# Layer-norm inverse standard deviation in `attend_in_order`: from ScalarE square root plus VectorE reciprocal to ScalarE logarithm and exponential

A Trainium2 kernel in raw Bass, reviewed for correctness before it was run.

## The reference

~~~python
import numpy as np
import jax
import jax.numpy as jnp
def _softmax(x, axis=-1):
    return jax.nn.softmax(x, axis=axis)
def _gelu(x):
    return jax.nn.gelu(x, approximate=True)
def _silu(x):
    return jax.nn.silu(x)
def _sigmoid(x):
    return jax.nn.sigmoid(x)
def _layernorm(x, axis=-1, eps=1e-05):
    m = jnp.mean(x, axis=axis, keepdims=True)
    v = jnp.var(x, axis=axis, keepdims=True)
    return (x - m) / jnp.sqrt(v + eps)
def _scatter_add(tgt, idx, src, axis=0):
    return tgt.at[idx].add(src)
def _segment_sum(src, seg, n):
    return jax.ops.segment_sum(src, seg, n)
kernel_name = 'mk_gnn_resnorm_d2_gnn_r8_756aa2'
def setup_inputs(seed: int=0):
    np.random.seed(seed)
    _w = jnp.asarray
    def _rec_inputs():
        import jax
        import jax.numpy as jnp
        _gk = jax.random.key(seed)
        x = -0.0001126 + 1 * jax.random.normal(jax.random.fold_in(_gk, 1), (12500, 256), jnp.float32)
        _s = jax.random.randint(jax.random.fold_in(_gk, 2), (100000,), 0, 12500, jnp.int32)
        _d = jax.random.randint(jax.random.fold_in(_gk, 3), (100000,), 0, 12500, jnp.int32)
        _loop = jnp.arange(12500, dtype=jnp.int32)
        src = jnp.concatenate([_s, _d, _loop])
        dst = jnp.concatenate([_d, _s, _loop])
        _o = jnp.argsort(dst, stable=True)
        src = src[_o]
        dst = dst[_o]
        edge_attr_4 = 0.00117183 + 1.0004 * jax.random.normal(jax.random.fold_in(_gk, 12), (212500, 4), jnp.float32)
        edge_attr_8 = -0.000615933 + 0.999959 * jax.random.normal(jax.random.fold_in(_gk, 13), (212500, 8), jnp.float32)
        node_vec1 = jax.random.uniform(jax.random.fold_in(_gk, 15), (12500, 1), jnp.float32, 0.0, 1)
        return (x, src, dst, edge_attr_4, edge_attr_8, node_vec1)
    x, src, dst, edge_attr_4, edge_attr_8, node_vec1 = _rec_inputs()
    def _L0_gnn_setup():
        import jax, jax.numpy as jnp
        import numpy as np
        import math
        N = 3750
        E = 75000
        MUL = 64
        NES = 8
        FCN = 64
        NUM_NEIGHBORS = 20.0
        SILU_NORM = 1.679
        INV_SQRT3 = 1.0 / math.sqrt(3.0)
        def _split(x):
            return (x[:, :MUL], x[:, MUL:].reshape(-1, MUL, 3))
        key = jax.random.key(seed)
        ks = jax.random.split(key, 16)
        inp = {'node_input': jax.random.normal(ks[0], (N, 4 * MUL), jnp.float32), 'node_attr': jnp.ones((N, 1), jnp.float32), 'edge_src': jax.random.randint(ks[1], (E,), 0, N), 'edge_dst': jax.random.randint(ks[2], (E,), 0, N), 'edge_attr': jax.random.normal(ks[3], (E, 4), jnp.float32), 'edge_scalars': jax.random.normal(ks[4], (E, NES), jnp.float32), 'sc_w0': jax.random.normal(ks[5], (MUL, MUL), jnp.float32), 'sc_w1': jax.random.normal(ks[6], (MUL, MUL), jnp.float32), 'lin1_w0': jax.random.normal(ks[7], (MUL, MUL), jnp.float32), 'lin1_w1': jax.random.normal(ks[8], (MUL, MUL), jnp.float32), 'fc_w1': jax.random.normal(ks[9], (NES, FCN), jnp.float32), 'fc_w2': jax.random.normal(ks[10], (FCN, 4 * MUL), jnp.float32), 'lin2_w00': jax.random.normal(ks[11], (MUL, MUL), jnp.float32), 'lin2_w01': jax.random.normal(ks[12], (MUL, MUL), jnp.float32), 'lin2_w10': jax.random.normal(ks[13], (MUL, MUL), jnp.float32), 'lin2_w11': jax.random.normal(ks[14], (MUL, MUL), jnp.float32)}
        return inp
    _L0_gnn_all = _L0_gnn_setup()
    _L0_gnn_in = {k: v for k, v in _L0_gnn_all.items() if k in ('sc_w0', 'sc_w1', 'lin1_w0', 'lin1_w1', 'fc_w1', 'fc_w2', 'lin2_w00', 'lin2_w01', 'lin2_w10', 'lin2_w11')}
    del _L0_gnn_all
    def _L1_gnn_setup():
        import jax, jax.numpy as jnp
        import numpy as np
        N_NODES = 6250
        N_EDGES = 100000
        IN_CH = 256
        HEADS = 8
        HEAD_DIM = 32
        NEG_SLOPE = 0.2
        LN_EPS = 1e-05
        SOFTMAX_EPS = 1e-16
        key = jax.random.key(seed)
        k1, k2, k3, k4 = jax.random.split(key, 4)
        x = jax.random.normal(k1, (N_NODES, IN_CH), dtype=jnp.float32)
        edge_index = jax.random.randint(k2, (2, N_EDGES), 0, N_NODES, dtype=jnp.int64)
        lin_w = jax.random.normal(k3, (IN_CH, HEADS * HEAD_DIM), dtype=jnp.float32) * (1.0 / np.sqrt(IN_CH))
        att = jax.random.normal(k4, (HEADS, 2 * HEAD_DIM), dtype=jnp.float32) * 0.1
        ln_w = jnp.ones((HEADS * HEAD_DIM,), dtype=jnp.float32)
        ln_b = jnp.zeros((HEADS * HEAD_DIM,), dtype=jnp.float32)
        return {'x': x, 'edge_index': edge_index, 'lin_w': lin_w, 'att': att, 'ln_w': ln_w, 'ln_b': ln_b}
    _L1_gnn_all = _L1_gnn_setup()
    _L1_gnn_in = {k: v for k, v in _L1_gnn_all.items() if k in ('lin_w', 'att', 'ln_w', 'ln_b')}
    del _L1_gnn_all
    return {'x': x, 'src': src, 'dst': dst, 'edge_attr_4': edge_attr_4, 'edge_attr_8': edge_attr_8, 'node_vec1': node_vec1, 'L0_gnn_sc_w0': _L0_gnn_in['sc_w0'], 'L0_gnn_sc_w1': _L0_gnn_in['sc_w1'], 'L0_gnn_lin1_w0': _L0_gnn_in['lin1_w0'], 'L0_gnn_lin1_w1': _L0_gnn_in['lin1_w1'], 'L0_gnn_fc_w1': _L0_gnn_in['fc_w1'], 'L0_gnn_fc_w2': _L0_gnn_in['fc_w2'], 'L0_gnn_lin2_w00': _L0_gnn_in['lin2_w00'], 'L0_gnn_lin2_w01': _L0_gnn_in['lin2_w01'], 'L0_gnn_lin2_w10': _L0_gnn_in['lin2_w10'], 'L0_gnn_lin2_w11': _L0_gnn_in['lin2_w11'], 'L1_gnn_lin_w': _L1_gnn_in['lin_w'], 'L1_gnn_att': _L1_gnn_in['att'], 'L1_gnn_ln_w': _L1_gnn_in['ln_w'], 'L1_gnn_ln_b': _L1_gnn_in['ln_b']}
def reference(x, src, dst, edge_attr_4, edge_attr_8, node_vec1, L0_gnn_sc_w0, L0_gnn_sc_w1, L0_gnn_lin1_w0, L0_gnn_lin1_w1, L0_gnn_fc_w1, L0_gnn_fc_w2, L0_gnn_lin2_w00, L0_gnn_lin2_w01, L0_gnn_lin2_w10, L0_gnn_lin2_w11, L1_gnn_lin_w, L1_gnn_att, L1_gnn_ln_w, L1_gnn_ln_b):
    import jax
    import jax.numpy as jnp
    def _L0_gnn_ref(node_input, node_attr, edge_src, edge_dst, edge_attr, edge_scalars, sc_w0, sc_w1, lin1_w0, lin1_w1, fc_w1, fc_w2, lin2_w00, lin2_w01, lin2_w10, lin2_w11):
        import jax, jax.numpy as jnp
        import numpy as np
        import math
        N = 3750
        E = 75000
        MUL = 64
        NES = 8
        FCN = 64
        NUM_NEIGHBORS = 20.0
        SILU_NORM = 1.679
        INV_SQRT3 = 1.0 / math.sqrt(3.0)
        def _split(x):
            return (x[:, :MUL], x[:, MUL:].reshape(-1, MUL, 3))
        n = node_input.shape[0]
        inv_mul = 1.0 / math.sqrt(MUL)
        x0, x1 = _split(node_input)
        a = node_attr
        s0 = x0 @ sc_w0 * a * inv_mul
        s1 = jnp.einsum('nuc,uv->nvc', x1, sc_w1) * a[:, :, None] * inv_mul
        y0 = x0 @ lin1_w0 * a * inv_mul
        y1 = jnp.einsum('nuc,uv->nvc', x1, lin1_w1) * a[:, :, None] * inv_mul
        h = jax.nn.silu(edge_scalars @ fc_w1 * (1.0 / math.sqrt(NES))) * SILU_NORM
        w = h @ fc_w2 * (1.0 / math.sqrt(FCN))
        w_a, w_b, w_c, w_d = (w[:, :MUL], w[:, MUL:2 * MUL], w[:, 2 * MUL:3 * MUL], w[:, 3 * MUL:])
        xg0 = y0[edge_src]
        xg1 = y1[edge_src]
        ea0 = edge_attr[:, :1]
        ea1 = edge_attr[:, 1:4]
        mid0 = w_a * xg0 * ea0
        mid1 = w_b * jnp.einsum('euc,ec->eu', xg1, ea1) * INV_SQRT3
        mid2 = (w_c * xg0)[:, :, None] * ea1[:, None, :]
        mid3 = (w_d * ea0)[:, :, None] * xg1
        mids = jnp.concatenate([mid0, mid1, mid2.reshape(-1, 3 * MUL), mid3.reshape(-1, 3 * MUL)], axis=1)
        agg = jax.ops.segment_sum(mids, edge_dst, num_segments=n)
        agg = agg * (1.0 / math.sqrt(NUM_NEIGHBORS))
        z0a = agg[:, :MUL]
        z0b = agg[:, MUL:2 * MUL]
        z1a = agg[:, 2 * MUL:5 * MUL].reshape(n, MUL, 3)
        z1b = agg[:, 5 * MUL:].reshape(n, MUL, 3)
        inv2 = 1.0 / math.sqrt(2 * MUL)
        o0 = (z0a @ lin2_w00 + z0b @ lin2_w01) * a * inv2
        o1 = (jnp.einsum('nuc,uv->nvc', z1a, lin2_w10) + jnp.einsum('nuc,uv->nvc', z1b, lin2_w11)) * a[:, :, None] * inv2
        c_s = math.sin(math.pi / 8.0)
        c_x = math.cos(math.pi / 8.0)
        out0 = c_s * s0 + c_x * o0
        out1 = c_s * s1 + c_x * o1
        return jnp.concatenate([out0, out1.reshape(n, 3 * MUL)], axis=1)
    def _L1_gnn_ref(x, edge_index, lin_w, att, ln_w, ln_b):
        import jax, jax.numpy as jnp
        import numpy as np
        N_NODES = 6250
        N_EDGES = 100000
        IN_CH = 256
        HEADS = 8
        HEAD_DIM = 32
        NEG_SLOPE = 0.2
        LN_EPS = 1e-05
        SOFTMAX_EPS = 1e-16
        N = x.shape[0]
        src, dst = (edge_index[0], edge_index[1])
        xp = (x @ lin_w).reshape(N, HEADS, HEAD_DIM)
        att_i, att_j = (att[:, :HEAD_DIM], att[:, HEAD_DIM:])
        a_i = jnp.einsum('nhc,hc->nh', xp, att_i)
        a_j = jnp.einsum('nhc,hc->nh', xp, att_j)
        alpha = a_i[dst] + a_j[src]
        alpha = jnp.where(alpha >= 0, alpha, NEG_SLOPE * alpha)
        amax = jax.ops.segment_max(alpha, dst, num_segments=N)
        amax = jnp.where(jnp.isfinite(amax), amax, 0.0)
        ex = jnp.exp(alpha - amax[dst])
        denom = jax.ops.segment_sum(ex, dst, num_segments=N)
        alpha = ex / (denom[dst] + SOFTMAX_EPS)
        msg = xp[src] * alpha[:, :, None]
        out = jax.ops.segment_sum(msg, dst, num_segments=N)
        out = out.reshape(N, HEADS * HEAD_DIM)
        mu = out.mean(axis=-1, keepdims=True)
        var = ((out - mu) ** 2).mean(axis=-1, keepdims=True)
        out = (out - mu) * jax.lax.rsqrt(var + LN_EPS) * ln_w + ln_b
        out = jax.nn.elu(out)
        return out + x
    edge_index = jnp.stack([src, dst])
    x = _layernorm(x + _L0_gnn_ref(x, node_vec1, src, dst, edge_attr_4, edge_attr_8, L0_gnn_sc_w0, L0_gnn_sc_w1, L0_gnn_lin1_w0, L0_gnn_lin1_w1, L0_gnn_fc_w1, L0_gnn_fc_w2, L0_gnn_lin2_w00, L0_gnn_lin2_w01, L0_gnn_lin2_w10, L0_gnn_lin2_w11), axis=-1)
    x = _layernorm(x + _L1_gnn_ref(x, edge_index, L1_gnn_lin_w, L1_gnn_att, L1_gnn_ln_w, L1_gnn_ln_b), axis=-1)
    return x
_drawn_inputs = setup_inputs
def setup_inputs(seed=0):
    import zlib
    import numpy as np
    out = dict(_drawn_inputs(seed))
    spreads = {'L1_gnn_ln_w': (1.0, 0.2), 'L1_gnn_ln_b': (0.0, 0.1)}
    factors = {}
    for name, (base, spread) in spreads.items():
        noise = np.random.default_rng([zlib.crc32(name.encode()), seed]).standard_normal(out[name].shape)
        drawn = base * np.exp(spread * noise) if base else spread * noise
        out[name] = jnp.asarray(drawn.astype(out[name].dtype))
    for name, factor in factors.items():
        out[name] = (out[name] * factor).astype(out[name].dtype)
    return out
~~~

## The kernel before

This version passed the check below.

Parts that the change does not touch are left out, as marked.

~~~python
import math
from contextlib import ExitStack
import concourse.bass as bass
from concourse import mybir
from concourse.alu_op_type import AluOpType as ALU
F32 = mybir.dt.float32
I32 = mybir.dt.int32
ACT = mybir.ActivationFunctionType
AX = mybir.AxisListType.X
P = 128
NODES = 12500
EDGES = 212500
FEAT = 256
MUL = 64
SCALARS = 8
HEADS = 8
HEAD_DIM = FEAT // HEADS
BATCH = 7
BATCHES = 2 * math.ceil(NODES / P / BATCH / 2)
NODE_TILES = BATCHES * BATCH
NODES_PAD = NODE_TILES * P
TILES = 14
HALF = TILES // 2
GROUP = TILES * P
GROUPS = 2 * math.ceil(EDGES / GROUP / 2)
EDGES_PAD = GROUPS * GROUP
PER_ROW = EDGES_PAD // P
WINDOW = 128
TABLE = NODES_PAD + WINDOW
ROUNDS = math.ceil(NODES_PAD / WINDOW)
ROUND_BLOCK = 14
BANKS = 4
AHEAD = 3
TURN = 4
SUB_TURN = 3
RUN = 3
SUB = RUN * P
ROWS = 32
GROUP_SUBS = 4
SUB_TILES = GROUP_SUBS * RUN
SUB_GROUPS = math.ceil(EDGES / (GROUP_SUBS * SUB))
SUBS = SUB_GROUPS * GROUP_SUBS
FULL_SUBS = math.ceil(EDGES / SUB)
TURN_SUBS = SUB_TURN * GROUP_SUBS
SUB_TURNS = math.ceil(SUB_GROUPS / SUB_TURN)
NODE_PAIR = 2 * P
NODE_PAIRS = NODES_PAD // NODE_PAIR
LOOP_PAIRS = SUB_TURNS - 2
TAIL_PAIRS = NODE_PAIRS - LOOP_PAIRS
SUM_WIDE = 10 * MUL
SUB_META = 6 * GROUP_SUBS * RUN
ATT_GROUPS = math.ceil(EDGES / GROUP)
HIDDEN_AT, COPY_AT, ADD_AT = 7, 1, 4
NEG = -1e30
SILU_NORM = 1.679
LN_EPS = 1e-5
SOFTMAX_EPS = 1e-16
NEG_SLOPE = 0.2
C_S = math.sin(math.pi / 8.0)
C_X = math.cos(math.pi / 8.0)
CONV_SCALE = C_X / math.sqrt(20.0) / math.sqrt(2 * MUL)
SELF_SCALE = C_S / math.sqrt(MUL)
# ... lines 63 to 82 left out
class Phase:
# ... lines 84 to 92 left out
    def sb(self, name, shape, dt=F32):
        return self.stack.enter_context(self.nc.sbuf_tensor(f"{self.name}_{name}", shape, dt))
    def ps(self, name, shape, dt=F32):
        return self.stack.enter_context(self.nc.psum_tensor(f"{self.name}_{name}", shape, dt))
    def sem(self, name):
        owner = self if self.kept is None else self.kept
        s = owner.stack.enter_context(self.nc.semaphore(f"{self.name}_{name}"))
# ... lines 100 to 115 left out
def project_sources(nc, io, c, y, att):
    DEEP = 4
    with Phase(nc, "lin1") as ph:
# ... lines 119 to 129 left out
        NODE_WEIGHTS = 14 + 2 * HEADS
# ... lines 131 to 141 left out
        with nc.Block(no_gpsimd_drain=True) as block:
# ... lines 143 to 169 left out
            def _(dve):
                nc.vector.memset(w[:], 0.0).then_inc(zeroed, 1)
                nc.vector.memset(c["one_row"][:], 1.0).then_inc(made, 1)
                nc.vector.memset(c["ln_eps"][:], LN_EPS).then_inc(made, 1)
                dve.wait_ge(loaded, 96)
                nc.vector.memset(c["first_dst"][:, 0:1], 0).then_inc(made, 1)
# ... lines 176 to 297 left out
            def _(act):
                act.wait_ge(factored, 1)
                for s in range(BATCHES):
                    if s >= DEEP:
                        act.wait_ge(y_out[s % DEEP], 16 * (s // DEEP))
                    for k in range(BATCH):
                        act.wait_ge(product, BATCH * s + k + 1)
                        nc.scalar.activation(yb[:, s % DEEP, k], acc[k][:, 0:FEAT], ACT.Copy,
                                             scale=c["factor8"][:, BATCH * s + k:BATCH * s + k + 1]).then_inc(scaled, 1)
                act.wait_ge(att_w_done, 1)
                nc.scalar.activation(c["w_proj"][:, :, FEAT:],
# ... lines 309 to 369 left out
def convolve_edges(nc, io, c, y, sums):
    with Phase(nc, "conv") as ph:
# ... lines 372 to 409 left out
        with Phase(nc, "conv_r") as rs:
# ... lines 411 to 418 left out
            def one_round():
                place()
                with nc.Block() as block:
# ... lines 422 to 514 left out
                    def _(act):
                        def silu(g, b, first):
# ... lines 517 to 521 left out
                            for q in range(2):
                                a = nc.scalar.activation(flat[:, q * half:(q + 1) * half], psum_h[q][:, 0:half],
                                                         ACT.Silu, scale=1.0 / math.sqrt(SCALARS))
                            a.then_inc(silu_done, 1)
                        def copy_out(g, b, first):
# ... lines 527 to 530 left out
                        def pair(i, first, last):
                            if first:
                                silu(0, 0, True)
                            for b in range(2):
                                g = 2 * i + b
                                for k in range(TILES):
# ... lines 537 to 542 left out
                                    nc.scalar.activation(mids[:, s, 0:4], raw[:, s, 0:4], ACT.Copy,
                                                         scale=ea[:, b, 4 * k:4 * k + 1]).then_inc(ad_done, 1)
                            if last:
                                copy_out(GROUPS - 1, 1, False)
# ... lines 547 to 619 left out
def convolve_in_order(nc, io, c, y, sums, x1, xpa, att, kept):
    PAIRS = SUB_TILES // 2
    HALF_PAIRS = PAIRS // 2
    DEPTH = SUB_TILES
    LEAD = 10
    with Phase(nc, "sub", kept) as ph:
# ... lines 626 to 649 left out
        stats = ph.sb("stats", [P, 2, 6])
        mean_var = ph.sb("mean_var", [P, 2, 2])
        std = ph.sb("std", [P, 2])
        rstd = ph.sb("rstd", [P, 2])
        out = ph.sb("out", [P, 2, 2, FEAT])
        out_t = ph.sb("out_t", [P, 2, 2, P])
# ... lines 656 to 679 left out
        stat_done, aggr_done = ph.sem("stat_done"), ph.sem("aggr_done")
        std_done, rstd_done, out_done = ph.sem("std_done"), ph.sem("rstd_done"), ph.sem("out_done")
        t_done, t_copied, p_done, p_copied = ph.sem("t_done"), ph.sem("t_copied"), ph.sem("p_done"), ph.sem("p_copied")
        pair_xt_dram = io["pair_x_t"].rearrange("(c f) n -> f c n", c=2)
        LAST_SUBS = FULL_SUBS - GROUP_SUBS * (SUB_GROUPS - 1)
        LAST_TILES = LAST_SUBS * RUN
# ... lines 686 to 701 left out
        with nc.Block(no_gpsimd_drain=True) as block:
# ... lines 703 to 977 left out
            def _(act):
                def silu(g, b, q, early):
# ... lines 980 to 982 left out
                    nc.scalar.activation(ht[:, b, q * HALF_PAIRS:(q + 1) * HALF_PAIRS].rearrange("f u p -> f (u p)"),
                                         psum_h[:, 0:HALF_PAIRS * P], ACT.Silu, scale=1.0 / math.sqrt(SCALARS))\
                        .then_inc(silu_done, 1)
                def copy_out(g, b, i, s):
# ... lines 987 to 993 left out
                def take_sums(n, j, bank, first):
# ... lines 995 to 997 left out
                    nc.scalar.activation(rows_t[:, j].rearrange("p q n -> p (q n)"), bank[:], ACT.Copy)\
                        .then_inc(turned_copied, 1)
                def root(n):
                    act.wait_ge(aggr_done, n + 1)
                    nc.scalar.activation(std[:], mean_var[:, :, 1], ACT.Sqrt, bias=c["ln_eps"][:]).then_inc(std_done, 1)
                def take_normed(n, bank, first):
                    act.wait_ge(t_done, n + 1)
# ... lines 1005 to 1015 left out
                def turn(i):
# ... lines 1017 to 1021 left out
                    for b in range(SUB_TURN):
# ... lines 1023 to 1044 left out
                        if b == 2 and sums_pair(i):
                            root(i - 1)
                in_subs(act, turn)
                for e in range(TAIL_PAIRS + 1):
# ... lines 1049 to 1056 left out
                    if e < TAIL_PAIRS:
                        root(tail[e][0])
                    if e + 1 < TAIL_PAIRS:
                        for j in range(2):
                            take_sums(tail[e + 1][0], j, psum_w[:, j], False)
            @block.vector
            def _(dve):
# ... lines 1064 to 1140 left out
                def moments(n):
# ... lines 1142 to 1145 left out
                    for j in range(2):
                        last = nc.vector.bn_aggr(mean_var[:, j], stats[:, j])
                    last.then_inc(aggr_done, 1)
                def normalise(n, buf, past, first):
                    dve.wait_ge(std_done, n + 1)
                    nc.vector.reciprocal(rstd[:], std[:]).then_inc(rstd_done, 1)
                    if past is not None:
                        dve.wait_ge(x1_out[buf], 16 * past)
                    if not first:
                        dve.wait_ge(t_done, n)
                    dve.wait_ge(rstd_done, n + 1)
                    for j in range(2):
                        last = nc.vector.tensor_scalar(out[:, buf, j], pre[:, j], mean_var[:, j, 0:1], rstd[:, j:j + 1],
                                                       ALU.subtract, ALU.mult)
                    last.then_inc(out_done, 1)
# ... lines 1161 to 1202 left out
def end_convolution(nc, io, c, sums, x1, xpa, att, chunks, kept=None):
    loads = 3
    OUT_AT = 5
    TURN = OUT_AT + 1
    TURNED = 4
    PAIR = 2 * BATCH
    with Phase(nc, f"mid{chunks}", kept) as ph:
# ... lines 1210 to 1224 left out
        stats = ph.sb("stats", [P, 2, BATCH, 6])
        mean_var = ph.sb("mean_var", [P, 2, BATCH, 2])
        std = ph.sb("std", [P, 2, BATCH])
        rstd = ph.sb("rstd", [P, 2, BATCH])
        out = ph.sb("out", [P, 2, BATCH, FEAT])
        out_t = ph.sb("out_t", [P, 2, 2, P])
# ... lines 1231 to 1243 left out
        stat_done, aggr_done = ph.sem("stat_done"), ph.sem("aggr_done")
        std_done, rstd_done, out_done = ph.sem("std_done"), ph.sem("rstd_done"), ph.sem("out_done")
        t_done, t_copied, p_done, p_copied = ph.sem("t_done"), ph.sem("t_copied"), ph.sem("p_done"), ph.sem("p_copied")
        att_done = ph.sem("att_done")
# ... lines 1248 to 1301 left out
        with nc.Block(no_gpsimd_drain=chunks == 5) as block:
# ... lines 1303 to 1397 left out
            def _(act):
                def pair(i, first, last):
                    def step(t, n, exists):
# ... lines 1401 to 1405 left out
                        if exists(4):
                            b, j = place_of(n - 4)
                            act.wait_ge(aggr_done, t - 3)
                            nc.scalar.activation(std[:, b, j:j + 1], mean_var[:, b, j, 1:2], ACT.Sqrt,
                                                 bias=c["ln_eps"][:]).then_inc(std_done, 1)
                        if exists(TURN):
                            r = (n - TURN) % 2
# ... lines 1413 to 1429 left out
            def _(dve):
                def fold(b, j, i, n, free):
                    if j == 0:
                        dve.wait_ge(x_in[b], 16 * loads * (i + 1))
                    if free:
                        dve.wait_ge(s_turned, PAIR * i + BATCH * b + j - 1)
                    f = fold_rows[:, n % 2]
# ... lines 1437 to 1439 left out
                def pair(i, first, last):
                    if chunks == 5 and first:
                        fold(0, 0, 0, 0, False)
                    def step(t, n, exists):
# ... lines 1444 to 1461 left out
                        if exists(3):
                            b, j = place_of(n - 3)
                            wait_alone(dve, stat_done, t - 2)
                            nc.vector.bn_aggr(mean_var[:, b, j], stats[:, b, j]).then_inc(aggr_done, 1)
                        if exists(OUT_AT):
                            b, j = place_of(n - OUT_AT)
                            dve.wait_ge(std_done, t - OUT_AT + 1)
                            nc.vector.reciprocal(rstd[:, b, j:j + 1], std[:, b, j:j + 1]).then_inc(rstd_done, 1)
                            dve.wait_ge(rstd_done, t - OUT_AT + 1)
                            if exists(OUT_AT + PAIR):
                                if j == 0:
                                    dve.wait_ge(stored[b], 16 * (i + (n - OUT_AT) // PAIR))
                                dve.wait_ge(t_done, t - OUT_AT - PAIR + 1)
                            nc.vector.tensor_scalar(out[:, b, j], pre[:, b, j], mean_var[:, b, j, 0:1],
                                                    rstd[:, b, j:j + 1], ALU.subtract, ALU.mult).then_inc(out_done, 1)
                    steps(i, first, last, step)
                in_pairs(dve, BATCHES, pair, 2)
# ... lines 1479 to 1616 left out
def attend_edges(nc, io, c, xpa, att, scores, sums):
    with Phase(nc, "att") as ph:
# ... lines 1619 to 1640 left out
        def one_round():
            place()
            with nc.Block() as block:
# ... lines 1644 to 1724 left out
                def _(act):
# ... lines 1726 to 1733 left out
                    def exponent(g, b, i, first):
# ... lines 1735 to 1737 left out
                        if not first:
                            act.wait_ge(agg_done, TILES * (g - 1))
                        nc.scalar.activation(xg[:, b, :, FEAT:], below[:], ACT.Exp).then_inc(prob_done, 1)
                    def copy_out(g, b, first):
                        act.wait_ge(agg_done, TILES * (g + 1))
# ... lines 1743 to 1809 left out
def attend_in_order(nc, io, c, xpa, att, x1, out_dram, kept):
    LINE = TILES + 2
    WIDE = FEAT + HEADS
    QUARTS = math.ceil(TILES / 4)
    PARTS = ((0, 4), (4, 8), (8, 11), (11, 14))
    with Phase(nc, "ord", kept) as ph:
# ... lines 1816 to 1835 left out
        best = ph.sb("best", [P, HEADS, LINE])
        chain_f = ph.sb("chain_f", [HEADS, 2, P + 1])
        chain_b = ph.sb("chain_b", [HEADS, P + 1])
        broken_t = ph.sb("broken_t", [HEADS, 2, P])
        raw = ph.sb("raw", [P, TILES, 2, HEADS])
        leaky = ph.sb("leaky", [P, TILES, 2, HEADS])
        zeros = ph.sb("zeros", [P, WIDE])
        below = ph.sb("below", [P, TILES, HEADS])
        tops = ph.sb("tops", [P, TURN, 2, HEADS])
        drop = ph.sb("drop", [1, HEADS])
        shrink = ph.sb("shrink", [1, HEADS])
        carry = ph.sb("carry", [1, WIDE])
        ln_row = ph.sb("ln_row", [1, 2 * FEAT])
        ln_w = ph.sb("ln_w", [P, FEAT])
        ln_b = ph.sb("ln_b", [P, FEAT])
        below_one = ph.sb("below_one", [P, 1])
        x_rows = ph.sb("x_rows", [P, 2, FEAT])
        inv = ph.sb("inv", [P, 2, HEADS])
        stats = ph.sb("stats", [P, 2, 6])
        mean_var = ph.sb("mean_var", [P, 2, 2])
        std = ph.sb("std", [P, 2])
        rstd = ph.sb("rstd", [P, 2])
        pre = ph.sb("pre", [P, 2, FEAT])
        bias = ph.sb("bias", [P, 1])
        low = ph.sb("low", [P, FEAT])
        power = ph.sb("power", [P, FEAT])
        res = ph.sb("res", [P, 2, FEAT])
        psum_s = ph.ps("s", [WINDOW, 4, P])
        psum_i = ph.ps("i", [P, 512])
        psum_m = ph.ps("m", [P, 4, P])
        psum_hand = ph.ps("hand_row", [1, 512])
        psum_prob = ph.ps("prob", [P, 512])
        psum_own = ph.ps("dve", [P, 512])
        psum_a = [ph.ps(f"a{b}", [P, 512]) for b in range(2)]
        meta_in = [ph.sem(f"meta_in{b}") for b in range(TURN)]
        rows_in = [ph.sem(f"rows_in{b}") for b in range(TURN)]
        zeroed, cleared = ph.sem("zeroed"), ph.sem("cleared")
        numbered, stepped, set_up = ph.sem("numbered"), ph.sem("stepped"), ph.sem("set_up")
        rel_done, sel_done, turned = ph.sem("rel_done"), ph.sem("sel_done"), ph.sem("turned")
        turned_copied, ai_done = ph.sem("turned_copied"), ph.sem("ai_done")
        changes, broke, prepared = ph.sem("changes"), ph.sem("broke"), ph.sem("prepared")
        own_done, ends_done, ends_turned = ph.sem("own_done"), ph.sem("ends_done"), ph.sem("ends_turned")
        started, chained, carries = ph.sem("started"), ph.sem("chained"), ph.sem("carries")
        best_done, ahead_done, own_carried = ph.sem("best_done"), ph.sem("ahead_done"), ph.sem("own_carried")
        raw_done, leaky_done, below_done, prob_done = (ph.sem(n) for n in ("raw", "leaky", "below", "prob_done"))
        handed, drop_part, drop_done = (ph.sem(n) for n in ("handed", "drop_part", "drop_done"))
        shrunk, carry_done = ph.sem("shrunk"), ph.sem("carry_done")
        msg_done, agg_done, summed = ph.sem("msg_done"), ph.sem("agg_done"), ph.sem("summed")
        copied, stored = ph.sem("agg_copied"), ph.sem("stored")
        ln_in, ln_spread, ln_made = ph.sem("ln_in"), ph.sem("ln_spread"), ph.sem("ln_made")
        x_in = [ph.sem(f"x_in{n}") for n in range(2)]
        inv_part, inv_done, divided = ph.sem("inv_part"), ph.sem("inv_done"), ph.sem("divided")
        stat_done, var_done = ph.sem("stat_done"), ph.sem("var_done")
        std_done, rstd_done = ph.sem("std_done"), ph.sem("rstd_done")
        centred, normed, low_done, power_done = (ph.sem(n) for n in ("centred", "normed", "low_done", "power_done"))
        elu_done, pre_done, bias_done, res_done = (ph.sem(n) for n in ("elu_done", "pre_done", "bias_done", "res_done"))
        line = "p h k -> p (h k)"
        spread_carries = psum_m[:].rearrange("p q f -> p (q f)")
        ramp = psum_own[:, 0:WINDOW]
        marks = psum_own[:, WINDOW:WINDOW + 2 * HEADS * LINE].rearrange("p (d h k) -> p d h k", d=2, h=HEADS)
        mine = psum_i[:, 0:TILES * HEADS].rearrange("p (k h) -> p k h", k=TILES)
        prob = psum_prob[:, 0:TILES * HEADS].rearrange("p (k h) -> p k h", k=TILES)
        def has(i, b, d):
            return type(i) is not int or 0 <= TURN * i + b + d < ATT_GROUPS
        with nc.Block(no_gpsimd_drain=True) as block:
            @block.sync
            def _(sp):
                def start_of(g):
                    return sp.value_load(c["start_i"][0:1, bass.ds(g, 1)], min_val=0, max_val=NODES_PAD)
                def load(g, b, first):
                    if not first:
                        wait_alone(sp, below_done, g - TURN + 1)
                    sp.dma_start(meta[:, b], io["att_meta"][bass.ds(g, 1)].rearrange("o p k -> (o p) k"))\
                        .then_inc(meta_in[b], 16)
# ... lines 1910 to 2063 left out
            def _(act):
                def take_own(g, b, i, first):
                    act.wait_ge(rows_in[b], 16 * TILES * (i + 1))
                    if not first:
                        act.wait_ge(best_done, g)
                    nc.scalar.activation(own[:, :, 1:TILES + 1], xg[:, b, :, FEAT:].rearrange("p k h -> p h k"),
                                         ACT.Copy).then_inc(own_done, 1)
                def turn_out(g, q, first):
                    act.wait_ge(turned, QUARTS * g + q + 1)
                    if q == 0 and not first:
                        act.wait_ge(ai_done, g)
                    size = min(4, TILES - 4 * q)
                    nc.scalar.activation(sel_t[:, 4 * q:4 * q + size], psum_s[:, 0:size], ACT.Copy)\
                        .then_inc(turned_copied, 1)
                def exponent(g, b, first):
                    act.wait_ge(below_done, g + 1)
                    if not first:
                        act.wait_ge(msg_done, TILES * g)
                    nc.scalar.activation(xg[:, b, :, FEAT:], below[:], ACT.Exp)
                    nc.scalar.activation(prob, below[:], ACT.Exp).then_inc(prob_done, 1)
                def copy_out(g, b):
                    act.wait_ge(summed, g + 1)
                    nc.scalar.activation(agg_s[:, b % 2], psum_a[b % 2][:, 0:WIDE], ACT.Copy).then_inc(copied, 1)
                def root(ready):
                    act.wait_ge(var_done, ready)
                    nc.scalar.activation(std[:], mean_var[:, :, 1], ACT.Sqrt, bias=c["ln_eps"][:]).then_inc(std_done, 1)
                def powers(g, b):
                    act.wait_ge(normed, g + 1)
                    nc.scalar.activation(low[:], psum_a[b % 2][:, 0:FEAT], ACT.Relu, scale=-1.0, bias=below_one[:])\
                        .then_inc(low_done, 1)
                    act.wait_ge(low_done, g + 1)
                    nc.scalar.activation(power[:], low[:], ACT.Exp, scale=-1.0).then_inc(power_done, 1)
                def results(g, b, free):
                    act.wait_ge(bias_done, g + 2)
                    if not free:
                        act.wait_ge(stored, 16 * (g - 1))
                    nc.scalar.activation(res[:, b % 2], pre[:, b % 2], ACT.Identity, scale=rstd[:, 1:2],
                                         bias=bias[:]).then_inc(res_done, 1)
                def turn(i):
                    if type(i) is int and i == 0:
                        act.wait_ge(set_up, 2)
                        take_own(0, 0, 0, True)
                        for q in range(QUARTS):
                            turn_out(0, q, True)
                        exponent(0, 0, True)
                    for b in range(TURN):
                        g = TURN * i + b
                        if not has(i, b, 0):
                            break
                        more = has(i, b, 1)
                        after, after_i = (b + 1) % TURN, i + (b + 1) // TURN
                        if has(i, b, -1):
                            copy_out(g - 1, (b - 1) % TURN)
                        if more:
                            take_own(g + 1, after, after_i, False)
                            for q in range(QUARTS):
                                turn_out(g + 1, q, False)
                        if has(i, b, -1):
                            act.wait_ge(drop_done, g)
                            nc.scalar.activation(shrink[:], drop[:], ACT.Exp).then_inc(shrunk, 1)
                            root(2 * g - 1)
                            powers(g - 1, (b - 1) % TURN)
                            if has(i, b, -2):
                                results(g - 2, (b - 2) % TURN, not has(i, b, -4))
                        if more:
                            exponent(g + 1, after, False)
                    if type(i) is int and i > 0:
                        g, b = ATT_GROUPS - 1, (ATT_GROUPS - 1) % TURN
                        copy_out(g, b)
                        root(2 * g + 1)
                        results(g - 1, (b - 1) % TURN, False)
                        powers(g, b)
                        root(2 * g + 2)
                        results(g, b, False)
                in_turns(act, ATT_GROUPS, TURN, turn)
            @block.vector
            def _(dve):
                nc.vector.memset(psum_own[:], NEG).then_inc(set_up, 1)
                nc.vector.memset(own[:], NEG).then_inc(set_up, 1)
                nc.vector.memset(hand[:], 0.0).then_inc(set_up, 1)
                nc.vector.memset(chain_b[:], NEG).then_inc(set_up, 1)
                nc.vector.memset(chain_f[:], NEG).then_inc(set_up, 1)
                nc.vector.tensor_copy(first_row[:], c["ident"][0:1, :]).then_inc(set_up, 1)
                nc.vector.memset(below_one[:], -1.0).then_inc(set_up, 1)
                nc.vector.memset(mean_var[:], 1.0).then_inc(set_up, 1)
                nc.vector.memset(zeros[:], 0.0).then_inc(zeroed, 1)
                dve.wait_ge(set_up, 8)
                nc.vector.tensor_copy(ramp, c["ramp"][:]).then_inc(set_up, 1)
                nc.vector.tensor_tensor(step_f[:, 1:], c["start_b"][:, 1:], c["start_b"][:, 0:GROUPS - 1],
                                        ALU.subtract).then_inc(stepped, 1)
                dve.wait_ge(stepped, 1)
                dve.wait_ge(numbered, 1)
                nc.vector.tensor_scalar(hand[:, 1:], step_f[:, 1:], row_no[:], None, ALU.is_equal)\
# ... lines 2157 to 2248 left out
                    nc.vector.tensor_scalar(inv[:, 0], psum_a[b % 2][:, FEAT:WIDE], SOFTMAX_EPS, None, ALU.add)\
                        .then_inc(inv_part, 1)
                def invert(g):
                    dve.wait_ge(inv_part, g + 1)
                    nc.vector.reciprocal(inv[:, 1], inv[:, 0]).then_inc(inv_done, 1)
                def divide(g, b):
                    dve.wait_ge(inv_done, g + 1)
                    x = rows_of(b).rearrange("p (h d) -> p h d", h=HEADS)
                    nc.vector.tensor_tensor(x, x, inv[:, 1].unsqueeze(2).to_broadcast([P, HEADS, HEAD_DIM]),
                                            ALU.mult).then_inc(divided, 1)
                def spreads(g, b, n):
                    if n == 0:
                        dve.wait_ge(divided, g + 1)
                        nc.vector.bn_stats(stats[:, 0], rows_of(b)).then_inc(stat_done, 1)
                    else:
                        dve.wait_ge(pre_done, g + 1)
                        nc.vector.bn_stats(stats[:, 1], pre[:, b % 2]).then_inc(stat_done, 1)
                def moments(g, n):
                    wait_alone(dve, stat_done, 2 * g + n + 1)
                    nc.vector.bn_aggr(mean_var[:, n], stats[:, n]).then_inc(var_done, 1)
                def invert_roots(g):
                    dve.wait_ge(std_done, g + 1)
                    nc.vector.reciprocal(rstd[:], std[:]).then_inc(rstd_done, 1)
                def centre(g, b):
                    nc.vector.scalar_tensor_tensor(out=rows_of(b), in0=rows_of(b), scalar=mean_var[:, 0, 0:1],
                                                   in1=ln_w[:], op0=ALU.subtract, op1=ALU.mult).then_inc(centred, 1)
                def shift_mean(g):
                    dve.wait_ge(rstd_done, g + 1)
                    nc.vector.scalar_tensor_tensor(out=bias[:], in0=mean_var[:, 1, 0:1], scalar=-1.0,
                                                   in1=rstd[:, 1:2], op0=ALU.mult, op1=ALU.mult)\
                        .then_inc(bias_done, 1)
                def norm(g, b):
                    dve.wait_ge(centred, g + 1)
                    nc.vector.scalar_tensor_tensor(out=rows_of(b), in0=rows_of(b), scalar=rstd[:, 0:1], in1=ln_b[:],
                                                   op0=ALU.mult, op1=ALU.add).then_inc(normed, 1)
                def elu(g, b):
                    dve.wait_ge(power_done, g + 1)
                    nc.vector.scalar_tensor_tensor(out=rows_of(b), in0=rows_of(b), scalar=-1.0, in1=power[:],
                                                   op0=ALU.max, op1=ALU.add).then_inc(elu_done, 1)
                def add_x(g, b, times):
                    dve.wait_ge(elu_done, g + 1)
                    dve.wait_ge(x_in[b % 2], times)
                    nc.vector.scalar_tensor_tensor(out=pre[:, b % 2], in0=x_rows[:, b % 2], scalar=2.0, in1=rows_of(b),
# ... lines 2292 to 2314 left out
                def turn(i):
# ... lines 2316 to 2324 left out
                    for b in range(TURN):
# ... lines 2326 to 2335 left out
                            denominators(g - 1, before)
                        if more:
                            find_ends(g + 1)
                        if past:
                            invert(g - 1)
                            divide(g - 1, before)
                        weigh(g, b, 1)
                        if past:
                            spreads(g - 1, before, 0)
                        if more:
                            chain(g + 1, after, False)
                        if past:
                            fall(g, b)
                            moments(g - 1, 0)
                        weigh(g, b, 2)
                        if past:
                            scale_carry(g)
                        if more:
                            maxima(g + 1)
                        if past:
                            invert_roots(g - 1)
                            centre(g - 1, before)
                            shift_mean(g - 1)
                            norm(g - 1, before)
                        weigh(g, b, 3)
                        if has(i, b, 2):
                            select(g + 2, (b + 2) % TURN, i + (b + 2) // TURN, not has(i, b, 2 - TURN))
                        if more:
                            logits(g + 1, after, False)
                        if past:
                            elu(g - 1, before)
                            add_x(g - 1, before, 16 * (2 * i + (b + 1) // 2))
                            spreads(g - 1, before, 1)
                            moments(g - 1, 1)
                    if type(i) is int and i > 0:
                        g, b = ATT_GROUPS - 1, (ATT_GROUPS - 1) % TURN
                        denominators(g, b)
                        invert(g)
                        divide(g, b)
                        spreads(g, b, 0)
                        moments(g, 0)
                        invert_roots(g)
                        centre(g, b)
                        shift_mean(g)
                        norm(g, b)
                        elu(g, b)
                        add_x(g, b, 16 * (g // 2 + 1))
                        spreads(g, b, 1)
                        moments(g, 1)
                        invert_roots(g + 1)
                        shift_mean(g + 1)
                in_turns(dve, ATT_GROUPS, TURN, turn)
def end_attention(nc, io, c, heads, x1, out_dram):
    with Phase(nc, "end") as ph:
        ln_row = ph.sb("ln_row", [1, 2 * FEAT])
        ones = ph.sb("ones", [1, P])
        ln_wb = ph.sb("ln_wb", [P, 2, FEAT])
        shape = [P, 2, BATCH, FEAT]
        rows = ph.sb("rows", [P, 2, BATCH, FEAT + HEADS])
        xn = ph.sb("xn", shape)
        inv = ph.sb("inv", [P, 2, BATCH, HEADS])
        o = ph.sb("o", [P, BATCH, FEAT])
        u = ph.sb("u", shape)
        low = ph.sb("low", shape)
        pre = ph.sb("pre", [P, BATCH, FEAT])
        res = ph.sb("res", shape)
        stats = ph.sb("stats", [P, 2, BATCH, 6])
        mean_var = ph.sb("mean_var", [P, 2, BATCH, 2])
        std = ph.sb("std", [P, 2, BATCH])
        rstd = ph.sb("rstd", [P, 2, BATCH])
        bias = ph.sb("bias", [P, 2, BATCH])
        psum_ln = ph.ps("ln", [P, 512])
        ln_in, one_set, ln_spread, ln_made = ph.sem("ln_in"), ph.sem("one_set"), ph.sem("ln_spread"), ph.sem("ln_made")
# ... lines 2409 to 2411 left out
        sum_done, inv_done, o_done = ph.sem("sum_done"), ph.sem("inv_done"), ph.sem("o_done")
        stat_done, var_done, std_done = ph.sem("stat_done"), ph.sem("var_done"), ph.sem("std_done")
        rstd_done, bias_done, normed = ph.sem("rstd_done"), ph.sem("bias_done"), ph.sem("normed")
        weighed, u_done, low_done, exp_done = (ph.sem(n) for n in ("weighed", "u_done", "low_done", "exp_done"))
        elu_done, pre_done, out_done = ph.sem("elu_done"), ph.sem("pre_done"), ph.sem("out_done")
        flat = "p j f -> p (j f)"
        with nc.Block() as block:
# ... lines 2419 to 2456 left out
            def _(act):
                def root(s, b, n):
                    act.wait_ge(var_done, BATCH * (2 * s + n + 1) if n == 0 else BATCH * (2 * s + 2))
                    nc.scalar.activation(std[:, n], mean_var[:, n, :, 1], ACT.Sqrt, bias=c["ln_eps"][:])\
                        .then_inc(std_done, 1)
                def norm(to, of, n, sem):
                    for j in range(BATCH):
                        nc.scalar.activation(to[:, j], of[:, j], ACT.Identity, scale=rstd[:, n, j:j + 1],
                                             bias=bias[:, n, j:j + 1]).then_inc(sem, 1)
                def pair(i, first, last):
                    for b in range(2):
                        s = 2 * i + b
                        root(s, b, 0)
                        act.wait_ge(bias_done, 2 * s + 1)
                        norm(u[:, b], o, 0, normed)
                        act.wait_ge(low_done, s + 1)
                        nc.scalar.activation(low[:, b], low[:, b], ACT.Exp).then_inc(exp_done, 1)
                        root(s, b, 1)
                        act.wait_ge(bias_done, 2 * s + 2)
                        if not first:
                            act.wait_ge(stored[b], 16 * i)
                        for j in range(BATCH):
                            a = nc.scalar.activation(res[:, b, j], pre[:, j], ACT.Identity,
                                                     scale=rstd[:, 1, j:j + 1], bias=bias[:, 1, j:j + 1])
                        a.then_inc(out_done, 1)
                in_pairs(act, BATCHES, pair)
            @block.vector
            def _(dve):
# ... lines 2485 to 2488 left out
                def norms(x, n, count):
# ... lines 2490 to 2492 left out
                    for j in range(BATCH):
                        nc.vector.bn_aggr(mean_var[:, n, j], stats[:, n, j]).then_inc(var_done, 1)
                    dve.wait_ge(std_done, count)
                    nc.vector.reciprocal(rstd[:, n], std[:, n]).then_inc(rstd_done, 1)
                    dve.wait_ge(rstd_done, count)
                    nc.vector.scalar_tensor_tensor(out=bias[:, n], in0=mean_var[:, n, :, 0], scalar=-1.0,
                                                   in1=rstd[:, n], op0=ALU.mult, op1=ALU.mult).then_inc(bias_done, 1)
                def pair(i, first, last):
                    for b in range(2):
# ... lines 2502 to 2505 left out
                        dve.wait_ge(sum_done, s + 1)
                        nc.vector.reciprocal(inv[:, 1], inv[:, 0]).then_inc(inv_done, 1)
                        dve.wait_ge(inv_done, s + 1)
                        for j in range(BATCH):
# ... lines 2510 to 2515 left out
                        norms(o, 0, 2 * s + 1)
                        dve.wait_ge(normed, BATCH * (s + 1))
                        wide = [P, BATCH, FEAT]
                        nc.vector.tensor_tensor(u[:, b], u[:, b], ln_wb[:, 0:1].to_broadcast(wide),
# ... lines 2520 to 2539 left out
def gnn(nc, io, out):
    def scratch(name, shape):
        return nc.dram_tensor(name, shape, F32, kind="Internal").ap()
# ... lines 2543 to 2550 left out
    with ExitStack() as ctx:
        def keep(name, shape, dt=F32):
            return ctx.enter_context(nc.sbuf_tensor(name, shape, dt))
        c = {
            "ident": keep("ident", [P, P]), "ramp": keep("ramp", [P, WINDOW]), "one_row": keep("one_row", [1, P]),
            "ln_eps": keep("ln_eps_col", [P, 1]),
            "factor": keep("factor", [P, NODE_TILES]), "pair_factor": keep("pair_factor", [P, NODE_TILES]), "factor8": keep("factor8", [P, NODE_TILES]),
            "first_dst": keep("first_dst", [1, GROUPS], I32), "last_dst": keep("last_dst", [1, GROUPS], I32),
# ... lines 2559 to 2643 left out
def kernel(**inputs):
# ... lines 2645 to 2648 left out
    io = {name[3:-5]: nc.dram_tensor(name, v.shape, mybir.dt.from_np(v.dtype), kind="ExternalInput").ap()
          for name, v in arrays.items()}
    out = nc.dram_tensor("out_0_dram", (TABLE, FEAT), F32, kind="ExternalOutput").ap()
# ... lines 2652 to 2655 left out
~~~

## The change

The in-order attention phase needs 1/sqrt(var + eps) twice per group. The change computes it wholly on ScalarE as exp(-0.5 * ln(var + eps)), so the engine uses `Ln` and `Exp`, which share a table set, and no longer alternates `Sqrt` with the softmax `Exp`. VectorE loses `invert_roots` and its reciprocal, and reads `rstd` directly once `rstd_done` is reached. New waits on `bias_done` and `normed` keep ScalarE from overwriting `rstd` while VectorE still reads the previous group's values.

~~~diff
--- before.py
+++ after.py
@@ -1852,9 +1852,9 @@
         x_rows = ph.sb("x_rows", [P, 2, FEAT])
         inv = ph.sb("inv", [P, 2, HEADS])
         stats = ph.sb("stats", [P, 2, 6])
         mean_var = ph.sb("mean_var", [P, 2, 2])
-        std = ph.sb("std", [P, 2])
+        log_var = ph.sb("log_var", [P, 2])
         rstd = ph.sb("rstd", [P, 2])
         pre = ph.sb("pre", [P, 2, FEAT])
         bias = ph.sb("bias", [P, 1])
         low = ph.sb("low", [P, FEAT])
@@ -1885,9 +1885,9 @@
         ln_in, ln_spread, ln_made = ph.sem("ln_in"), ph.sem("ln_spread"), ph.sem("ln_made")
         x_in = [ph.sem(f"x_in{n}") for n in range(2)]
         inv_part, inv_done, divided = ph.sem("inv_part"), ph.sem("inv_done"), ph.sem("divided")
         stat_done, var_done = ph.sem("stat_done"), ph.sem("var_done")
-        std_done, rstd_done = ph.sem("std_done"), ph.sem("rstd_done")
+        log_done, rstd_done = ph.sem("log_done"), ph.sem("rstd_done")
         centred, normed, low_done, power_done = (ph.sem(n) for n in ("centred", "normed", "low_done", "power_done"))
         elu_done, pre_done, bias_done, res_done = (ph.sem(n) for n in ("elu_done", "pre_done", "bias_done", "res_done"))
         line = "p h k -> p (h k)"
         spread_carries = psum_m[:].rearrange("p q f -> p (q f)")
@@ -2083,11 +2083,17 @@
                     nc.scalar.activation(prob, below[:], ACT.Exp).then_inc(prob_done, 1)
                 def copy_out(g, b):
                     act.wait_ge(summed, g + 1)
                     nc.scalar.activation(agg_s[:, b % 2], psum_a[b % 2][:, 0:WIDE], ACT.Copy).then_inc(copied, 1)
-                def root(ready):
+                def inverse_roots(g, ready, free):
                     act.wait_ge(var_done, ready)
-                    nc.scalar.activation(std[:], mean_var[:, :, 1], ACT.Sqrt, bias=c["ln_eps"][:]).then_inc(std_done, 1)
+                    nc.scalar.activation(log_var[:], mean_var[:, :, 1], ACT.Ln, bias=c["ln_eps"][:])\
+                        .then_inc(log_done, 1)
+                    if not free:
+                        act.wait_ge(bias_done, g)
+                        act.wait_ge(normed, g)
+                    act.wait_ge(log_done, g + 1)
+                    nc.scalar.activation(rstd[:], log_var[:], ACT.Exp, scale=-0.5).then_inc(rstd_done, 1)
                 def powers(g, b):
                     act.wait_ge(normed, g + 1)
                     nc.scalar.activation(low[:], psum_a[b % 2][:, 0:FEAT], ACT.Relu, scale=-1.0, bias=below_one[:])\
                         .then_inc(low_done, 1)
@@ -2120,21 +2126,21 @@
                                 turn_out(g + 1, q, False)
                         if has(i, b, -1):
                             act.wait_ge(drop_done, g)
                             nc.scalar.activation(shrink[:], drop[:], ACT.Exp).then_inc(shrunk, 1)
-                            root(2 * g - 1)
+                            inverse_roots(g - 1, 2 * g - 1, not has(i, b, -2))
                             powers(g - 1, (b - 1) % TURN)
                             if has(i, b, -2):
                                 results(g - 2, (b - 2) % TURN, not has(i, b, -4))
                         if more:
                             exponent(g + 1, after, False)
                     if type(i) is int and i > 0:
                         g, b = ATT_GROUPS - 1, (ATT_GROUPS - 1) % TURN
                         copy_out(g, b)
-                        root(2 * g + 1)
+                        inverse_roots(g, 2 * g + 1, False)
                         results(g - 1, (b - 1) % TURN, False)
                         powers(g, b)
-                        root(2 * g + 2)
+                        inverse_roots(g + 1, 2 * g + 2, False)
                         results(g, b, False)
                 in_turns(act, ATT_GROUPS, TURN, turn)
             @block.vector
             def _(dve):
@@ -2265,11 +2271,8 @@
                         nc.vector.bn_stats(stats[:, 1], pre[:, b % 2]).then_inc(stat_done, 1)
                 def moments(g, n):
                     wait_alone(dve, stat_done, 2 * g + n + 1)
                     nc.vector.bn_aggr(mean_var[:, n], stats[:, n]).then_inc(var_done, 1)
-                def invert_roots(g):
-                    dve.wait_ge(std_done, g + 1)
-                    nc.vector.reciprocal(rstd[:], std[:]).then_inc(rstd_done, 1)
                 def centre(g, b):
                     nc.vector.scalar_tensor_tensor(out=rows_of(b), in0=rows_of(b), scalar=mean_var[:, 0, 0:1],
                                                    in1=ln_w[:], op0=ALU.subtract, op1=ALU.mult).then_inc(centred, 1)
                 def shift_mean(g):
@@ -2352,9 +2355,8 @@
                             scale_carry(g)
                         if more:
                             maxima(g + 1)
                         if past:
-                            invert_roots(g - 1)
                             centre(g - 1, before)
                             shift_mean(g - 1)
                             norm(g - 1, before)
                         weigh(g, b, 3)
@@ -2373,17 +2375,15 @@
                         invert(g)
                         divide(g, b)
                         spreads(g, b, 0)
                         moments(g, 0)
-                        invert_roots(g)
                         centre(g, b)
                         shift_mean(g)
                         norm(g, b)
                         elu(g, b)
                         add_x(g, b, 16 * (g // 2 + 1))
                         spreads(g, b, 1)
                         moments(g, 1)
-                        invert_roots(g + 1)
                         shift_mean(g + 1)
                 in_turns(dve, ATT_GROUPS, TURN, turn)
 def end_attention(nc, io, c, heads, x1, out_dram):
     with Phase(nc, "end") as ph:
~~~

## The check

The check is the build for the chip, then a run in the instruction-level simulator with its race detector on. The run must end, and the outputs must be finite and agree with the reference within bounds. The ways it can end:

A. it passes
B. a data race: two accesses to the same memory (SBUF, PSUM or DRAM) that nothing orders, a PSUM bank conflict among them
C. a semaphore race: a wait that different increments can meet, or an increment or clear that is not ordered with a wait and can change what the wait sees
D. deadlock or hang: instructions wait on each other for ever, whether the build finds the cycle, the simulator stops, or the run times out
E. NaN or inf turns up in an output or on the way
F. wrong values: finite, but they differ from the reference by more than the check allows
G. a read of memory that was never written or still holds another tile's data, or an access out of bounds
H. the build refuses the kernel: no space, an operand or instruction that the hardware rules do not allow, or a check of the builder such as low-precision accumulation
I. the chip stops the program with an error

## The review, before the run

**Least trusted: `mean_var` between `moments(g, 0)` and `centre(g, b)` on VectorE.**
- `moments` ends in `nc.vector.bn_aggr(mean_var[:, n], stats[:, n]).then_inc(var_done, 1)`. `centre` reads `scalar=mean_var[:, 0, 0:1]` and holds no wait.
- Before the change, `invert_roots(g)` stood between them with `dve.wait_ge(std_done, g + 1)`. ScalarE raises `std_done` only after `act.wait_ge(var_done, ready)`, with ready = 2g+1. That wait therefore also proved that `bn_aggr` had landed.
- The change deletes that wait. The replacement `dve.wait_ge(rstd_done, g + 1)` sits in `shift_mean`, one call after `centre`.

In the tail, g = ATT_GROUPS - 1 = 118. VectorE now issues `bn_aggr` (`var_done` reaches 237) and then `centre(118)` directly. No semaphore and no other instruction lies between them.

In the loop, `weigh(g, b, 2)`, `scale_carry(g)` and `maxima(g + 1)` lie between. Their bodies are not all shown. A wait on `shrunk` there would not help, because ScalarE raises `shrunk` before it waits on `var_done`. The tail has no such cover in any case.

VectorE issue order is not enough. The Trainium skill's VectorE page (DVE Perf Modes) says its drain does not make a same-engine read-after-write safe. It reports a `[P,1]` statistic used as the next op's scalar operand being read stale. The kernel follows this rule elsewhere: `spreads` waits on `divided`, `moments` on `stat_done`, `norm` on `centred`, and ScalarE's `powers` on its own `low_done`. A race detector should report write `bn_aggr` against read `centre` on `mean_var`.

**Checked and found safe**
- `rstd` read on VectorE: `shift_mean` waits `rstd_done >= g+1`. `norm` follows it on the same engine.
- `rstd` overwrite: `inverse_roots(g)` waits `bias_done >= g` and `normed >= g`. These are the last reads by `shift_mean(g-1)` and `norm(g-1)`. Only group 0 skips them.
- `rstd` in ScalarE's `results(g)`: `act.wait_ge(bias_done, g + 2)` implies that VectorE saw `rstd_done >= g+2`. The next Exp into `rstd` comes later on the same engine, behind the `log_done` wait on an Ln issued after `results(g)`.
- `log_var`: `act.wait_ge(log_done, g + 1)` orders Ln before Exp. The next Ln follows a `normed` wait that implies the previous Exp finished.
- `mean_var` against ScalarE's Ln: `moments(g, 1)` comes after VectorE's `rstd_done` wait, so Ln has finished reading. `shift_mean` reads `mean_var[:, 1, 0:1]` behind the same chain.
- `bias` reuse: `shift_mean(g)` waits for an Exp issued after `results(g-2)`.
- PSUM rows: `divide` already writes them in place before `centre`, so the copy-out ordering does not rest on the deleted wait.

**Counts**
- `rstd_done` and `log_done` rise once per call. Calls run 0..118 plus 119, giving 120.
- The final `shift_mean(119)` wants 120, and `results(118)` wants `bias_done` 120.
- ScalarE's new waits at iteration g want g-1, which earlier VectorE work supplies. There is no cycle.

**Numerics and initial data**
- `mean_var` starts at 1.0, variance is non-negative and eps is added, so Ln stays finite.
- exp(-0.5 ln v) adds only a small relative error.
- `log_var` has the shape of `std`, and the semaphore count is unchanged.

Chances: A 9%, B 83%, C 2%, D 2%, E 1%, F 1%, G 1%, H 1%, I 0%.
Forecast: B

## The result

The version failed with a data race.

~~~text
RaceCondition: Single-core race (core 0)
READ(ord_mean_var) without proper synchronization with prior op WRITE(ord_mean_var) which is DVE instruction #10349, but this READ is only synchronized with DVE instructions through #10348.
Prior Instruction I-10191 : DVE BNStatsAggregate out=[dt.float32@ord_mean_var_set:[[4, 128], [1, 2]]] in=[dt.float32@ord_stats_set:[[12, 128], [1, 6]]]  update:S[ord_var_done]++1
Current Instruction I-10196 : DVE TensorScalarPtr out=[dt.float32@ord_a1_set:[[512, 128], [1, 256]]] in=[dt.float32@ord_a1_set:[[512, 128], [1, 256]], dt.float32@ord_mean_var_set:[[4, 128], [1, 1]], dt.float32@ord_ln_w_set:[[256, 128], [1, 256]]] op0=AluOpType.subtract reverse0=False op1=AluOpType.mult reverse1=False apply_transpose=False is_tensor_scalar_addr=False is_scalar_tensor_tensor=True is_tensor_tensor_scan=False negate_second_output=False  update:S[ord_centred]++1
~~~

## The repair

A later version passed the same check. Against the failing version:

~~~diff
--- before.py
+++ after.py
@@ -2267,18 +2267,19 @@
                         dve.wait_ge(divided, g + 1)
                         nc.vector.bn_stats(stats[:, 0], rows_of(b)).then_inc(stat_done, 1)
                     else:
                         dve.wait_ge(pre_done, g + 1)
                         nc.vector.bn_stats(stats[:, 1], pre[:, b % 2]).then_inc(stat_done, 1)
                 def moments(g, n):
                     wait_alone(dve, stat_done, 2 * g + n + 1)
                     nc.vector.bn_aggr(mean_var[:, n], stats[:, n]).then_inc(var_done, 1)
                 def centre(g, b):
+                    dve.wait_ge(var_done, 2 * g + 1)
                     nc.vector.scalar_tensor_tensor(out=rows_of(b), in0=rows_of(b), scalar=mean_var[:, 0, 0:1],
                                                    in1=ln_w[:], op0=ALU.subtract, op1=ALU.mult).then_inc(centred, 1)
                 def shift_mean(g):
                     dve.wait_ge(rstd_done, g + 1)
                     nc.vector.scalar_tensor_tensor(out=bias[:], in0=mean_var[:, 1, 0:1], scalar=-1.0,
                                                    in1=rstd[:, 1:2], op0=ALU.mult, op1=ALU.mult)\
                         .then_inc(bias_done, 1)
                 def norm(g, b):
                     dve.wait_ge(centred, g + 1)
~~~

## Why

The fault is a missing order between two VectorE instructions that share `mean_var`. `moments(g, 0)` writes it:

`nc.vector.bn_aggr(mean_var[:, n], stats[:, n]).then_inc(var_done, 1)`

`centre(g, b)` reads it as `scalar=mean_var[:, 0, 0:1]` and contains no wait.

Before the change, `invert_roots` ran just before `centre` and held `dve.wait_ge(std_done, g + 1)`. ScalarE raised `std_done` from `root`, which first ran `act.wait_ge(var_done, ready)`. For group g, ready was 2g+1, the count reached when `bn_aggr` of group g with n = 0 completes. The wait that visibly protected `std` therefore also ordered `bn_aggr` before `centre`.

The change removed `invert_roots` with its wait. The wait that remains, `dve.wait_ge(rstd_done, g + 1)`, was already in `shift_mean`, which runs after `centre`. So in the reported trip and in the tail `centre` is issued with nothing that proves `bn_aggr` has landed.

The tool reports that edge. The prior instruction is `BNStatsAggregate` with `update:S[ord_var_done]++1`. The current one reads `ord_mean_var_set:[[4, 128], [1, 1]]` and `ord_ln_w_set` and has `update:S[ord_centred]++1`, so it is `centre`. The write is DVE instruction #10349, and the read is synchronised only through #10348. The detector does not take VectorE issue order as synchronisation.

The report comes from the loop, not the tail. ATT_GROUPS is ceil(212500 / 1792) = 119, so the tail handles group 118, with b = 118 % 4 = 2 and row buffer 0. The message names `ord_a1`, an odd buffer. This rests on `rows_of(b)` choosing `psum_a[b % 2]`, as the other helpers do; its body is left out. The gap from I-10191 to I-10196 also fits the loop, where `weigh(g, b, 2)` and `scale_carry(g)` stand between the two. None of their waits covered the write in the reported trip. The tail lacks the edge too, but the run stopped before showing it.

The repair adds one line at the head of `centre`:

`dve.wait_ge(var_done, 2 * g + 1)`

In the code shown, `var_done` rises only in `moments`, twice per group in order. Groups 0..g-1 give 2g, and `bn_aggr` of group g with n = 0 makes it 2g+1. The wait therefore holds until exactly that write completes, in the loop and in the tail. It cannot block for ever, because VectorE has already issued that `bn_aggr`. This is a real completion wait, so it cures the fault and does not merely silence the check. The repaired version passed.

`Ln`, `Exp`, `log_var` and `log_done` have nothing to do with the race, nor do ScalarE's new waits on `bias_done` and `normed`, which guard `rstd`. The repair leaves all of them as they were. `shift_mean` reads `mean_var[:, 1, 0:1]` behind its own `rstd_done` wait and needed nothing.

Not settled: which group the report belongs to, and why group 0, whose rows lie in buffer 0, was not reported first. Moving the `rstd_done` wait ahead of `centre` would also restore the order through ScalarE; not run.

## On a chip

It could do harm on a chip: the Trainium skill's page "VectorE: DVE Perf Modes" reports that a `[P,1]` statistic from `tensor_reduce`, used as the next instruction's scalar operand without a semaphore, was read stale in every trial. The tail matches that shape, since `centre` directly follows `bn_aggr` and could subtract the previous group's mean. In the loop other VectorE work appears to lie between, and the page says one intervening instruction removed the effect; `bn_aggr` itself is not among its measurements, and no chip run is shown.

## The review in hindsight

The review named the cause and the letter. The deciding step was asking what the deleted wait had proved besides `std` being ready: "That wait therefore also proved that `bn_aggr` had landed." It then noticed that the remaining wait "sits in `shift_mean`, one call after `centre`" and that VectorE issue order does not make the read safe.

Its choice of site was narrower than the result. It argued mainly from the tail, group 118, and left the loop open because bodies between are left out. The report names `ord_a1`, while group 118 uses buffer 0, so the loop site raced first. The remark that a wait on `shrunk` would not help already pointed there: ScalarE raises `shrunk` before `inverse_roots` waits on `var_done`.

The items it listed as safe, such as the `rstd` overwrite waits and the counts up to 120, stayed unchanged in the version that passed.

## What to carry to other kernels

When a change deletes an instruction together with its wait, list everything that the wait proved through the other engine's own waits, not only the buffer it was written for. Then check every later reader on the same engine for a remaining semaphore path back to its writer. On VectorE, program order does not count as that path: the race detector rejects it, and the skill page reports stale scalar operands on silicon. A wait on the producer's own count at the consumer makes the edge explicit, provided that the count cannot be reached before that write completes, and it does not rest on another engine's waits.
